# A change to a kernel

A Trainium2 kernel in raw Bass. Each change is traced through the code before it is run; then its result is given, and at the end why.

## The inputs

From the reference program:

~~~python
kernel_name = 'mk_cond_resid_d1_seqx_r2_0828ef'
_drawn_inputs = setup_inputs
def setup_inputs(seed: int=0):
    np.random.seed(seed)
    _w = jnp.asarray
    def _rec_inputs():
        import jax
        import jax.numpy as jnp
        _rk = jax.random.key(seed)
        x = 7.22e-05 + 1 * jax.random.normal(jax.random.fold_in(_rk, 1), (32, 512, 512), jnp.float32)
        _lenS = 512 - jax.random.randint(jax.random.fold_in(_rk, 7), (32,), 0, max(1, 512 // 4) + 1, jnp.int32)
        _lenS2 = 512 - jax.random.randint(jax.random.fold_in(_rk, 8), (32,), 0, max(1, 512 // 4) + 1, jnp.int32)
        fside_BxSxS_0 = 4.13588e-05 + 0.999923 * jax.random.normal(jax.random.fold_in(_rk, 11), (32, 512, 512), jnp.float32)
        itok_B_0_5 = jax.random.randint(jax.random.fold_in(_rk, 12), (32,), 0, 6, jnp.int32)
        return (x, fside_BxSxS_0, itok_B_0_5)
    x, fside_BxSxS_0, itok_B_0_5 = _rec_inputs()
    def _L0_cond_setup():
        import jax, jax.numpy as jnp
        import numpy as np
        B, S, D = (8, 512, 512)
        NUM_STAGES = 6
        key = jax.random.key(seed)
        k1, k2, k3, k4, k5 = jax.random.split(key, 5)
        return {'query': jax.random.normal(k1, (B, S, D), dtype=jnp.float32), 'key': jax.random.normal(k2, (B, S, D), dtype=jnp.float32), 'value': jax.random.normal(k3, (B, S, D), dtype=jnp.float32), 'braak_embed': jax.random.normal(k4, (NUM_STAGES, D), dtype=jnp.float32), 'braak_stages': jax.random.randint(k5, (B,), 0, NUM_STAGES, dtype=jnp.int64)}
    _L0_cond_all = _L0_cond_setup()
    _L0_cond_in = {k: v for k, v in _L0_cond_all.items() if k in ('braak_embed',)}
    del _L0_cond_all
    return {'x': x, 'fside_BxSxS_0': fside_BxSxS_0, 'itok_B_0_5': itok_B_0_5, 'L0_cond_braak_embed': _L0_cond_in['braak_embed']}
def setup_inputs(seed=0):
    import zlib
    import numpy as np
    out = dict(_drawn_inputs(seed))
    spreads = {}
    factors = {}
    for name, (base, spread) in spreads.items():
        noise = np.random.default_rng([zlib.crc32(name.encode()), seed]).standard_normal(out[name].shape)
        drawn = base * np.exp(spread * noise) if base else spread * noise
        out[name] = jnp.asarray(drawn.astype(out[name].dtype))
    for name, factor in factors.items():
        out[name] = (out[name] * factor).astype(out[name].dtype)
    return out
~~~

## The kernel

This version passes the check below.

~~~python
import numpy as np
import concourse.bass as bass
from concourse import mybir
from concourse.alu_op_type import AluOpType as ALU
F32 = mybir.dt.float32
F32R = mybir.dt.float32r
I32 = mybir.dt.int32
ACT = mybir.ActivationFunctionType
AX = mybir.AxisListType
P = 128
Q = 32
EVEN_PORTS, ODD_PORTS = (0, 1), (2, 3)
QUADRANTS = (0, 2, 1, 3)
LEAD_K = 5
LEAD_Q = 2
LEAD_X = 3
LEAD_V = 1
LAG_SUM = 1
LAG_PT = 2
LAG_O = 3
UNROLL = 8
FIRST = 11
def attention(nc, x, f, stage, embed, out):
    B, S, D = x.shape
    C = S // P
    R = S // Q
    N = B * C
    STAGES = embed.shape[0]
    assert S == D == C * P and C == 4 and N % UNROLL == 0
    assert LEAD_K - LEAD_Q >= C - 1 and LEAD_V + LAG_PT >= C - 1
    ROUNDS = (N - LEAD_K - FIRST + 1) // UNROLL
    LAST = N - 1 + LAG_O
    x_rows = x.rearrange("b (i p) d -> b p i d", p=P)
    out_rows = out.rearrange("b (i p) d -> b p i d", p=P)
    v_rows = f.rearrange("b (c p) d -> b p c d", p=P)
    x_blocks = x.rearrange("b (r t) (a n) -> b a t r n", t=Q, a=C)
    f_blocks = f.rearrange("b (r t) (a n) -> b a t r n", t=Q, a=C)
    def sb(name, shape, dt=F32):
        return nc.alloc_sbuf_tensor(name, shape, dt)
    x_sb = sb("x_sb", [P, 2 * C, D])
    v_sb = sb("v_sb", [P, 2, C, D])
    xb_sb = sb("xb_sb", [P, 2, R, P])
    kb_sb = sb("kb_sb", [P, 2, R, P])
    qT_hi = sb("qT_hi", [P, 4, C, P], F32R)
    qT_lo = sb("qT_lo", [P, 4, C, P], F32R)
    kT_hi = sb("kT_hi", [P, 2, C, S], F32R)
    kT_lo = sb("kT_lo", [P, 2, C, S], F32R)
    v_hi = sb("v_hi", [P, 2, C, D], F32R)
    v_lo = sb("v_lo", [P, 2, C, D], F32R)
    p_sb = sb("p_sb", [P, 2, S])
    pb_sb = sb("pb_sb", [P, 4, C, P])
    pT_hi = sb("pT_hi", [P, 2, C, P], F32R)
    pT_lo = sb("pT_lo", [P, 2, C, P], F32R)
    negmax = sb("negmax", [P, 4])
    rowsum = sb("rowsum", [P, 4])
    rowinv = sb("rowinv", [P, 8])
    o_sb = sb("o_sb", [P, 4, D])
    bias = sb("bias", [P, R, B])
    embed_sb = sb("embed_sb", [STAGES, S])
    stage_i = sb("stage_i", [STAGES, C, B], I32)
    stage_f = sb("stage_f", [STAGES, C * B])
    wrap = sb("wrap", [STAGES, C * B])
    onehot = sb("onehot", [STAGES, C * B])
    own_i = sb("own_i", [STAGES, 1], I32)
    own_f = sb("own_f", [STAGES, 1])
    ps_s = [nc.alloc_psum_tensor(f"ps_s{n}", [P, S], F32) for n in range(2)]
    ps_o = [nc.alloc_psum_tensor(f"ps_o{n}", [P, D], F32) for n in range(2)]
    ps_pT = nc.alloc_psum_tensor("ps_pT", [P, C, P], F32)
    ps_q = nc.alloc_psum_tensor("ps_q", [P, C, P], F32)
    ps_k = [nc.alloc_psum_tensor(f"ps_k{n}", [P, S], F32) for n in range(2)]
    ps_bias = ps_o[0]
    sem = nc.alloc_semaphore
    table_loaded = sem("table_loaded")
    own_ready = sem("own_ready")
    setup_step = sem("setup_step")
    onehot_ready = sem("onehot_ready")
    bias_in_psum = sem("bias_in_psum")
    bias_ready = sem("bias_ready")
    x_loaded = [sem(f"x_loaded{n}") for n in range(4)]
    v_loaded = [sem(f"v_loaded{n}") for n in range(2)]
    xb_loaded = [sem(f"xb_loaded{n}") for n in range(2)]
    kb_loaded = [sem(f"kb_loaded{n}") for n in range(2)]
    q_ready = sem("q_ready")
    qT_done = sem("qT_done")
    qhi_done = sem("qhi_done")
    qlo_done = sem("qlo_done")
    kT_done = sem("kT_done")
    khi_done = sem("khi_done")
    klo_done = sem("klo_done")
    vhi_done = sem("vhi_done")
    vlo_done = sem("vlo_done")
    scores_done = sem("scores_done")
    max_done = sem("max_done")
    exp_done = sem("exp_done")
    moved = [sem(f"moved{n}") for n in range(4)]
    pT_done = sem("pT_done")
    phi_done = sem("phi_done")
    plo_done = sem("plo_done")
    inv_done = sem("inv_done")
    values_done = sem("values_done")
    scaled_done = sem("scaled_done")
    out_done = sem("out_done")
    stored = [sem(f"stored{n}") for n in range(2)]
    def wait(eng, s, m, per_round, c):
        if isinstance(m, int):
            if per_round * m + c > 0:
                eng.wait_ge(s, per_round * m + c)
        else:
            assert c > 0, "a wait in a loop starts at zero or below"
            eng.wait_ge(s, m * per_round + c)
    def exists(m, c):
        return 0 <= UNROLL * m + c < N if isinstance(m, int) else True
    def run_steps(eng, step, rounds=ROUNDS, last=LAST):
        for c in range(FIRST):
            step(0, c)
        with eng.Fori(0, rounds) as m:
            for c in range(FIRST, FIRST + UNROLL):
                step(m, c)
        for c in range(FIRST, last + 1 - UNROLL * rounds):
            step(rounds, c)
    def load_x_blocks(queue, m, b, quadrants):
        for a in quadrants:
            queue.dma_start(xb_sb[Q * a:Q * a + Q, b % 2, :, :], x_blocks[2 * m + b, a, :, :, :]
                            ).then_inc(xb_loaded[b % 2], 16)
    def load_key_blocks(queue, m, b, quadrants):
        for a in quadrants:
            queue.dma_start(kb_sb[Q * a:Q * a + Q, b % 2, :, :], f_blocks[2 * m + b, a, :, :, :]
                            ).then_inc(kb_loaded[b % 2], 16)
    with nc.Block() as block:
        @block.sync
        def _(sp):
            def load_x(m, j):
                b, half, slot = 2 * m + j // 2, j % 2, j % 4
                sp.dma_start(x_sb[:, 2 * slot:2 * slot + 2, :], x_rows[b, :, 2 * half:2 * half + 2, :]
                             ).then_inc(x_loaded[slot], 16)
            def load_values(m, b):
                sp.dma_start(v_sb[:, b % 2, :, :], v_rows[2 * m + b, :, :, :]).then_inc(v_loaded[b % 2], 16)
            def store(m, j):
                half = j % 2
                sp.dma_start(out_rows[2 * m + j // 2, :, 2 * half:2 * half + 2, :],
                             o_sb[:, 2 * half:2 * half + 2, :]).then_inc(stored[half], 16)
            def move_probabilities(m, c):
                for a in QUADRANTS:
                    sp.dma_start(pb_sb[Q * a:Q * a + Q, c % 4, :, :], p_sb[:, c % 2, P * a:P * a + P]
                                 ).then_inc(moved[c % 4], 16)
            def count(m, c):
                value = m * UNROLL + c
                if not isinstance(m, int):
                    sp.compute_val(value)
                return value
            def reach(s, n):
                if not isinstance(n, int) or n > 0:
                    sp.wait_ge(s, n)
            def step(m, c):
                b, phase = c // C, c % C
                moves, loads = exists(m, c), exists(m, c + 2 * C)
                j = 2 * b + phase // 2
                stores = phase % 2 == 1 and exists(m, 2 * j - 4)
                all_of_batch, pair_done = count(m, 4 * b + 4), count(m, 2 * j - 2)
                slot_transposed, tile_done = count(m, c - 3), count(m, c + 1)
                if phase == 0 and loads:
                    reach(kT_done, all_of_batch)
                if phase == 2 and loads:
                    reach(qT_done, all_of_batch)
                if phase == 3 and loads:
                    reach(vlo_done, all_of_batch)
                if stores:
                    reach(out_done, pair_done)
                if moves:
                    reach(pT_done, slot_transposed)
                    reach(exp_done, tile_done)
                    move_probabilities(m, c)
                if phase == 0 and loads:
                    load_key_blocks(sp, m, b + 2, EVEN_PORTS)
                if phase == 2 and loads:
                    load_x_blocks(sp, m, b + 2, EVEN_PORTS)
                if phase == 3 and loads:
                    load_values(m, b + 2)
                if stores:
                    store(m, j - 2)
                if phase % 2 == 1 and exists(m, 2 * j + 4):
                    load_x(m, j + 2)
            load_key_blocks(sp, 0, 0, QUADRANTS[:1])
            sp.dma_start(stage_i[:, :, :], stage.rearrange("(n a b) -> n a b", n=1, a=1).broadcast_to([STAGES, C, B])
                         ).then_inc(table_loaded, 16)
            sp.dma_start(embed_sb[:, :], embed).then_inc(table_loaded, 16)
            load_key_blocks(sp, 0, 0, QUADRANTS[1:])
            load_x_blocks(sp, 0, 0, QUADRANTS)
            load_key_blocks(sp, 0, 1, QUADRANTS)
            load_values(0, 0)
            load_x_blocks(sp, 0, 1, QUADRANTS)
            load_x(0, 0)
            load_x(0, 1)
            load_values(0, 1)
            run_steps(sp, step, rounds=ROUNDS - 1, last=N + 3)
            for half in range(2):
                sp.wait_ge(stored[half], 16 * B)
        @block.gpsimd
        def _(pool):
            pool.iota(own_i[:, :], pattern=[[0, 1]], base=0, channel_multiplier=1).then_inc(own_ready, 1)
            def split_values(m, c):
                if not exists(m, c):
                    return
                half, j = c // C % 2, c % C
                wait(pool, vhi_done, m, 8, c + 1)
                pool.tensor_tensor(v_lo[:, half, j, :], v_sb[:, half, j, :], v_hi[:, half, j, :].bitcast(F32),
                                   ALU.subtract).then_inc(vlo_done, 1)
            def add_bias(m, c):
                if not exists(m, c):
                    return
                if c % C == 0:
                    wait(pool, xb_loaded[c // C % 2], m, 64, 64 * (c // 8 + 1))
                half, rows = c // C % 2, slice(c % C * C, c % C * C + C)
                tile = xb_sb[:, half, rows, :]
                pool.tensor_tensor(tile, tile, bias[:, rows, bass.ds(2 * m + c // C, 1)].to_broadcast([P, C, P]),
                                   ALU.add).then_inc(q_ready, 1)
            def result(m, c):
                if not exists(m, c):
                    return
                if c % 2 == 0:
                    wait(pool, x_loaded[c // 2 % 4], m, 16, 16 * (c // 8 + 1))
                wait(pool, scaled_done, m, 8, c + 1)
                pool.tensor_tensor(o_sb[:, c % 4, :], o_sb[:, c % 4, :], x_sb[:, c % 8, :], ALU.add
                                   ).then_inc(out_done, 1)
            def step(m, c):
                add_bias(m, c + LEAD_X)
                split_values(m, c + LEAD_V)
                result(m, c - LAG_O)
            pool.wait_ge(bias_ready, 1)
            for c in range(LEAD_X):
                add_bias(0, c)
            for c in range(LEAD_V):
                split_values(0, c)
            run_steps(pool, step)
        @block.scalar
        def _(act):
            def high_queries(m, c):
                if not exists(m, c):
                    return
                wait(act, qT_done, m, 8, c + 1)
                wait(act, scores_done, m, 8, c - 3)
                act.activation(qT_hi[:, c % 4, :, :], ps_q[:, :, :], ACT.Copy).then_inc(qhi_done, 1)
                if c % C == C - 1 and exists(m, c + 2 * C):
                    load_x_blocks(act, m, c // C + 2, ODD_PORTS)
            def high_keys(m, c):
                if not exists(m, c):
                    return
                b, j = c // C, c % C
                wait(act, kT_done, m, 8, c + 1)
                if j == 0:
                    wait(act, scores_done, m, 8, 4 * (b - 1))
                act.activation(kT_hi[:, b % 2, j, :], ps_k[c % 2][:, :], ACT.Copy).then_inc(khi_done, 1)
                if j == C - 1 and exists(m, c + 2 * C):
                    load_key_blocks(act, m, b + 2, ODD_PORTS)
            def high_values(m, c):
                if not exists(m, c):
                    return
                b, j = c // C, c % C
                if j == 0:
                    wait(act, v_loaded[b % 2], m, 16, 16 * (b // 2 + 1))
                    wait(act, values_done, m, 8, 4 * (b - 1))
                act.activation(v_hi[:, b % 2, j, :], v_sb[:, b % 2, j, :], ACT.Copy).then_inc(vhi_done, 1)
            def high_probabilities(m, c):
                if not exists(m, c):
                    return
                wait(act, pT_done, m, 8, c + 1)
                wait(act, values_done, m, 8, c - 1)
                act.activation(pT_hi[:, c % 2, :, :], ps_pT[:, :, :], ACT.Copy).then_inc(phi_done, 1)
            def exponentials(m, c):
                if not exists(m, c):
                    return
                wait(act, max_done, m, 8, c + 1)
                wait(act, moved[(c - 2) % 4], m, 128, 64 * ((c - 2) // 4 + 1))
                wait(act, inv_done, m, 8, c - 3)
                act.activation(p_sb[:, c % 2, :], ps_s[c % 2][:, :], ACT.Exp, bias=negmax[:, c % 4:c % 4 + 1],
                               accum_out=rowsum[:, c % 4:c % 4 + 1]).then_inc(exp_done, 1)
            def scale(m, c):
                if not exists(m, c):
                    return
                wait(act, values_done, m, 8, c + 1)
                wait(act, inv_done, m, 8, c + 1)
                if c % 2 == 0:
                    wait(act, stored[c // 2 % 2], m, 32, 16 * (c // 4))
                act.activation(o_sb[:, c % 4, :], ps_o[c % 2][:, :], ACT.Copy, scale=rowinv[:, c % 8:c % 8 + 1]
                               ).then_inc(scaled_done, 1)
            def step(m, c):
                exponentials(m, c)
                high_keys(m, c + LEAD_K)
                high_queries(m, c + LEAD_Q)
                high_values(m, c + LEAD_V)
                high_probabilities(m, c - LAG_PT)
                scale(m, c - LAG_O)
            for c in range(3):
                high_keys(0, c)
            high_queries(0, 0)
            high_keys(0, 3)
            high_queries(0, 1)
            high_keys(0, 4)
            for c in range(LEAD_V):
                high_values(0, c)
            run_steps(act, step, rounds=ROUNDS - 1)
        @block.vector
        def _(dve):
            dve.wait_ge(table_loaded, 32)
            dve.tensor_copy(stage_f[:, :], stage_i[:, :, :]).then_inc(setup_step, 1)
            dve.wait_ge(own_ready, 1)
            dve.tensor_copy(own_f[:, :], own_i[:, :]).then_inc(setup_step, 1)
            dve.wait_ge(setup_step, 2)
            dve.tensor_scalar(wrap[:, :], stage_f[:, :], 0.0, float(STAGES), ALU.is_lt, ALU.mult
                              ).then_inc(setup_step, 1)
            dve.wait_ge(setup_step, 3)
            dve.tensor_tensor(stage_f[:, :], stage_f[:, :], wrap[:, :], ALU.add).then_inc(setup_step, 1)
            dve.wait_ge(setup_step, 4)
            dve.tensor_scalar(wrap[:, :], stage_f[:, :], 0.0, float(STAGES - 1), ALU.max, ALU.min
                              ).then_inc(setup_step, 1)
            dve.wait_ge(setup_step, 5)
            dve.tensor_scalar(onehot[:, :], wrap[:, :], own_f[:, 0:1], None, ALU.is_equal
                              ).then_inc(onehot_ready, 1)
            def transpose_keys(m, c):
                if not exists(m, c):
                    return
                b, j = c // C, c % C
                if j == 0:
                    wait(dve, kb_loaded[b % 2], m, 64, 64 * (b // 2 + 1))
                wait(dve, klo_done, m, 8, c - 1)
                dve.transpose(ps_k[c % 2][:, :].rearrange("p (a c t) -> p a c t", a=C, c=C),
                              kb_sb[:, b % 2, :, Q * j:Q * j + Q].rearrange("p (c a) t -> p a c t", a=C)
                              ).then_inc(kT_done, 1)
            def transpose_queries(m, c):
                if not exists(m, c):
                    return
                wait(dve, q_ready, m, 8, c + 1)
                wait(dve, qlo_done, m, 8, c)
                rows = slice(c % C * C, c % C * C + C)
                dve.transpose(ps_q[:, :, :].rearrange("p c (r s) -> p r c s", s=Q),
                              xb_sb[:, c // C % 2, rows, :].rearrange("p r (c u) -> p r c u", u=Q)
                              ).then_inc(qT_done, 1)
            def low(m, c, dst, src, hi, done, hi_done):
                wait(dve, hi_done, m, 8, c + 1)
                dve.tensor_tensor(dst, src, hi.bitcast(F32), ALU.subtract).then_inc(done, 1)
            def low_queries(m, c):
                if exists(m, c):
                    low(m, c, qT_lo[:, c % 4, :, :], ps_q[:, :, :], qT_hi[:, c % 4, :, :], qlo_done, qhi_done)
            def low_keys(m, c):
                if exists(m, c):
                    b, j = c // C % 2, c % C
                    low(m, c, kT_lo[:, b, j, :], ps_k[c % 2][:, :], kT_hi[:, b, j, :], klo_done, khi_done)
            def low_probabilities(m, c):
                if exists(m, c):
                    low(m, c, pT_lo[:, c % 2, :, :], ps_pT[:, :, :], pT_hi[:, c % 2, :, :], plo_done, phi_done)
            def maximum(m, c):
                if not exists(m, c):
                    return
                wait(dve, scores_done, m, 8, c + 1)
                wait(dve, exp_done, m, 8, c - 3)
                dve.reduce_max(negmax[:, c % 4:c % 4 + 1], ps_s[c % 2][:, :], axis=AX.X, negate=True
                               ).then_inc(max_done, 1)
            def inverse(m, c):
                if not exists(m, c):
                    return
                wait(dve, exp_done, m, 8, c + 1)
                wait(dve, scaled_done, m, 8, c - 7)
                dve.reciprocal(rowinv[:, c % 8:c % 8 + 1], rowsum[:, c % 4:c % 4 + 1]).then_inc(inv_done, 1)
            def transpose_probabilities(m, c):
                if not exists(m, c):
                    return
                wait(dve, moved[c % 4], m, 128, 64 * (c // 4 + 1))
                wait(dve, plo_done, m, 8, c)
                dve.transpose(ps_pT[:, :, :].rearrange("p c (j r) -> p r c j", r=C),
                              pb_sb[:, c % 4, :, :].rearrange("p r (c u) -> p r c u", u=Q)).then_inc(pT_done, 1)
            def step(m, c):
                maximum(m, c)
                transpose_keys(m, c + LEAD_K)
                transpose_queries(m, c + LEAD_Q)
                transpose_probabilities(m, c - LAG_PT)
                low_keys(m, c + LEAD_K)
                low_queries(m, c + LEAD_Q)
                low_probabilities(m, c - LAG_PT)
                inverse(m, c - LAG_SUM)
            transpose_keys(0, 0)
            transpose_keys(0, 1)
            low_keys(0, 0)
            dve.wait_ge(bias_in_psum, 1)
            dve.transpose(bias[:, :, :], ps_bias[:, :]).then_inc(bias_ready, 1)
            transpose_keys(0, 2)
            low_keys(0, 1)
            transpose_queries(0, 0)
            transpose_keys(0, 3)
            low_queries(0, 0)
            low_keys(0, 2)
            transpose_queries(0, 1)
            low_keys(0, 3)
            low_queries(0, 1)
            transpose_keys(0, 4)
            low_keys(0, 4)
            run_steps(dve, step)
        @block.tensor
        def _(pe):
            def split_product(bank, lhs_hi, lhs_lo, rhs_hi, rhs_lo, before):
                terms = [t for n in range(C) for t in
                         ((lhs_lo[n], rhs_hi[n]), (lhs_hi[n], rhs_lo[n]), (lhs_hi[n], rhs_hi[n]))]
                for n, (lhs, rhs) in enumerate(terms):
                    before(n)
                    last = pe.matmul(bank, lhs, rhs, start=(n == 0), stop=(n == len(terms) - 1))
                return last
            def scores(m, c):
                if not exists(m, c):
                    return
                b = c // C
                wait(pe, qlo_done, m, 8, c + 1)
                def before(n):
                    if isinstance(m, int) and UNROLL * m + c == 0 and n % 3 == 0:
                        pe.wait_ge(klo_done, n // 3 + 1)
                wait(pe, exp_done, m, 8, c - 1)
                split_product(ps_s[c % 2][:, :],
                              [qT_hi[:, c % 4, n, :] for n in range(C)], [qT_lo[:, c % 4, n, :] for n in range(C)],
                              [kT_hi[:, b % 2, n, :] for n in range(C)], [kT_lo[:, b % 2, n, :] for n in range(C)],
                              before).then_inc(scores_done, 1)
            def values(m, c):
                if not exists(m, c):
                    return
                b = c // C
                wait(pe, plo_done, m, 8, c + 1)
                def before(n):
                    if c % C == 0 and n == 1:
                        wait(pe, vlo_done, m, 8, 4 * (b + 1))
                wait(pe, scaled_done, m, 8, c - 1)
                split_product(ps_o[c % 2][:, :],
                              [pT_hi[:, c % 2, n, :] for n in range(C)], [pT_lo[:, c % 2, n, :] for n in range(C)],
                              [v_hi[:, b % 2, n, :] for n in range(C)], [v_lo[:, b % 2, n, :] for n in range(C)],
                              before
                              ).then_inc(values_done, 1)
            def step(m, c):
                scores(m, c)
                values(m, c - LAG_O)
            pe.wait_ge(onehot_ready, 1)
            pe.matmul(ps_bias[:, :], onehot[:, :], embed_sb[:, :], start=True, stop=True).then_inc(bias_in_psum, 1)
            run_steps(pe, step)
def kernel(**inputs):
    import concourse.bacc as bacc
    from concourse.bass_utils import run_bass_kernel_spmd
    nc = bacc.Bacc("TRN2", target_bir_lowering=False, num_devices=1)
    names = ["x", "fside_BxSxS_0", "itok_B_0_5", "L0_cond_braak_embed"]
    arrays = {f"in_{n}": np.ascontiguousarray(inputs[n]) for n in names}
    args = [nc.dram_tensor(n, a.shape, mybir.dt.from_np(a.dtype), kind="ExternalInput").ap()
            for n, a in arrays.items()]
    out = nc.dram_tensor("out", arrays["in_x"].shape, F32, kind="ExternalOutput").ap()
    attention(nc, *args, out)
    result = run_bass_kernel_spmd(nc, [arrays], core_ids=[0])
    return result.results[0]["out"]
~~~

## The check

Each version is built for the chip and then run in the instruction-level simulator with its race detector on. The run must end, and the outputs must be finite and agree with the reference within bounds. A version can fail by a data race, a semaphore race, a deadlock, NaN or inf, wrong values, a read of memory that it has not written, or a refusal by the build. The simulator fills memory that was never written with NaN and refuses most reads of bytes that still belong to an earlier tile.

## Change 1, to the kernel above

~~~diff
--- before.py
+++ after.py
@@ -9,7 +9,6 @@
 AX = mybir.AxisListType
 P = 128
 Q = 32
-EVEN_PORTS, ODD_PORTS = (0, 1), (2, 3)
 QUADRANTS = (0, 2, 1, 3)
 LEAD_K = 5
 LEAD_Q = 2
@@ -118,14 +117,6 @@
                 step(m, c)
         for c in range(FIRST, last + 1 - UNROLL * rounds):
             step(rounds, c)
-    def load_x_blocks(queue, m, b, quadrants):
-        for a in quadrants:
-            queue.dma_start(xb_sb[Q * a:Q * a + Q, b % 2, :, :], x_blocks[2 * m + b, a, :, :, :]
-                            ).then_inc(xb_loaded[b % 2], 16)
-    def load_key_blocks(queue, m, b, quadrants):
-        for a in quadrants:
-            queue.dma_start(kb_sb[Q * a:Q * a + Q, b % 2, :, :], f_blocks[2 * m + b, a, :, :, :]
-                            ).then_inc(kb_loaded[b % 2], 16)
     with nc.Block() as block:
         @block.sync
         def _(sp):
@@ -133,8 +124,16 @@
                 b, half, slot = 2 * m + j // 2, j % 2, j % 4
                 sp.dma_start(x_sb[:, 2 * slot:2 * slot + 2, :], x_rows[b, :, 2 * half:2 * half + 2, :]
                              ).then_inc(x_loaded[slot], 16)
+            def load_x_blocks(m, b):
+                for a in QUADRANTS:
+                    sp.dma_start(xb_sb[Q * a:Q * a + Q, b % 2, :, :], x_blocks[2 * m + b, a, :, :, :]
+                                 ).then_inc(xb_loaded[b % 2], 16)
             def load_values(m, b):
                 sp.dma_start(v_sb[:, b % 2, :, :], v_rows[2 * m + b, :, :, :]).then_inc(v_loaded[b % 2], 16)
+            def load_key_blocks(m, b, quadrants=QUADRANTS):
+                for a in quadrants:
+                    sp.dma_start(kb_sb[Q * a:Q * a + Q, b % 2, :, :], f_blocks[2 * m + b, a, :, :, :]
+                                 ).then_inc(kb_loaded[b % 2], 16)
             def store(m, j):
                 half = j % 2
                 sp.dma_start(out_rows[2 * m + j // 2, :, 2 * half:2 * half + 2, :],
@@ -171,24 +170,24 @@
                     reach(exp_done, tile_done)
                     move_probabilities(m, c)
                 if phase == 0 and loads:
-                    load_key_blocks(sp, m, b + 2, EVEN_PORTS)
+                    load_key_blocks(m, b + 2)
                 if phase == 2 and loads:
-                    load_x_blocks(sp, m, b + 2, EVEN_PORTS)
+                    load_x_blocks(m, b + 2)
                 if phase == 3 and loads:
                     load_values(m, b + 2)
                 if stores:
                     store(m, j - 2)
                 if phase % 2 == 1 and exists(m, 2 * j + 4):
                     load_x(m, j + 2)
-            load_key_blocks(sp, 0, 0, QUADRANTS[:1])
+            load_key_blocks(0, 0, QUADRANTS[:1])
             sp.dma_start(stage_i[:, :, :], stage.rearrange("(n a b) -> n a b", n=1, a=1).broadcast_to([STAGES, C, B])
                          ).then_inc(table_loaded, 16)
             sp.dma_start(embed_sb[:, :], embed).then_inc(table_loaded, 16)
-            load_key_blocks(sp, 0, 0, QUADRANTS[1:])
-            load_x_blocks(sp, 0, 0, QUADRANTS)
-            load_key_blocks(sp, 0, 1, QUADRANTS)
+            load_key_blocks(0, 0, QUADRANTS[1:])
+            load_x_blocks(0, 0)
+            load_key_blocks(0, 1)
             load_values(0, 0)
-            load_x_blocks(sp, 0, 1, QUADRANTS)
+            load_x_blocks(0, 1)
             load_x(0, 0)
             load_x(0, 1)
             load_values(0, 1)
@@ -240,8 +239,6 @@
                 wait(act, qT_done, m, 8, c + 1)
                 wait(act, scores_done, m, 8, c - 3)
                 act.activation(qT_hi[:, c % 4, :, :], ps_q[:, :, :], ACT.Copy).then_inc(qhi_done, 1)
-                if c % C == C - 1 and exists(m, c + 2 * C):
-                    load_x_blocks(act, m, c // C + 2, ODD_PORTS)
             def high_keys(m, c):
                 if not exists(m, c):
                     return
@@ -250,8 +247,6 @@
                 if j == 0:
                     wait(act, scores_done, m, 8, 4 * (b - 1))
                 act.activation(kT_hi[:, b % 2, j, :], ps_k[c % 2][:, :], ACT.Copy).then_inc(khi_done, 1)
-                if j == C - 1 and exists(m, c + 2 * C):
-                    load_key_blocks(act, m, b + 2, ODD_PORTS)
             def high_values(m, c):
                 if not exists(m, c):
                     return
@@ -285,8 +280,8 @@
                                ).then_inc(scaled_done, 1)
             def step(m, c):
                 exponentials(m, c)
+                high_queries(m, c + LEAD_Q)
                 high_keys(m, c + LEAD_K)
-                high_queries(m, c + LEAD_Q)
                 high_values(m, c + LEAD_V)
                 high_probabilities(m, c - LAG_PT)
                 scale(m, c - LAG_O)
@@ -298,7 +293,7 @@
             high_keys(0, 4)
             for c in range(LEAD_V):
                 high_values(0, c)
-            run_steps(act, step, rounds=ROUNDS - 1)
+            run_steps(act, step)
         @block.vector
         def _(dve):
             dve.wait_ge(table_loaded, 32)
@@ -370,11 +365,11 @@
                               pb_sb[:, c % 4, :, :].rearrange("p r (c u) -> p r c u", u=Q)).then_inc(pT_done, 1)
             def step(m, c):
                 maximum(m, c)
+                transpose_queries(m, c + LEAD_Q)
                 transpose_keys(m, c + LEAD_K)
-                transpose_queries(m, c + LEAD_Q)
                 transpose_probabilities(m, c - LAG_PT)
+                low_queries(m, c + LEAD_Q)
                 low_keys(m, c + LEAD_K)
-                low_queries(m, c + LEAD_Q)
                 low_probabilities(m, c - LAG_PT)
                 inverse(m, c - LAG_SUM)
             transpose_keys(0, 0)
~~~

### Trace

**Step 1. Hunks in order.**
- Constants: `EVEN_PORTS, ODD_PORTS` is removed.
- The two loaders taking a `queue` are removed and redefined inside the `sync` block, both with `sp.dma_start`. They touch `xb_sb`, `kb_sb`, `xb_loaded` and `kb_loaded`.
- SP step: phase 0 loads all four quadrants of `kb_sb`, and phase 2 all four of `xb_sb`. The SP prologue calls only change signature.
- ACT: the loads after `high_queries` and `high_keys` are removed.
- ACT step: `high_queries(m, c + LEAD_Q)` now precedes `high_keys(m, c + LEAD_K)`.
- ACT loop: `rounds` goes from `ROUNDS - 1` to the default `ROUNDS`.
- DVE step: `transpose_queries` precedes `transpose_keys`, and `low_queries` precedes `low_keys`.

**Step 2. Names and sizes.** x is (32, 512, 512), so B=32, C=4 and N=128. The port constants were used only by the four calls rewritten or removed. ACT no longer calls either loader, so no name dangles. No allocation changes.

**Step 3. Does SP guard the two quadrants that ACT used to load?** For keys, `if phase == 0 and loads: reach(kT_done, all_of_batch)` waits for 4b+4, the count after all four transposes that read `kb_sb[:, b % 2]`. At b=0 that is 4, at b=15 it is 64. Only afterwards does SP issue batch b+2 into the same half. For queries, phase 2 waits `qT_done` ≥ 4b+4. Each of those transposes waited on `q_ready`, so Pool's in-place bias writes into that half are finished as well. Both waits were printed and remain, and they cover the whole tile rather than two quadrants.

**Step 4. Load counts.** Four DMAs of 16 give 64 per batch, the number that `64 * (b // 2 + 1)` and `64 * (c // 8 + 1)` expect. Can increments of batch b+2 help satisfy the wait for batch b? They are issued after the transposes of batch b, which themselves follow that wait, directly on DVE for `kb_loaded` and through `q_ready` for `xb_loaded`. The increments therefore do not mix.

**Step 5. Loop ranges.** ROUNDS = (128 − 5 − 11 + 1) // 8 = 14. ACT's loop now covers c = 11 to 122. Inside it `exists` is always true, and the largest index is `high_keys` at 122+5 = 127, which is legal. The former c+8 load guard is gone from ACT, so 14 rounds no longer overreach. The tail with m=14 runs c=11..18, that is 123 to 130, and checks `exists` with integers. SP still runs 13 rounds, up to 114. Its c+8 load test at 122 is valid. Loop wait constants stay positive: `high_queries` at c=13 uses 10, and `high_keys` at c=16 uses 12.

**Step 6. Deadlock from the new order?** DVE step c is now max(c), tQ(c+2), tK(c+5), tP(c−2), lowQ(c+2), lowK(c+5), lowP(c−2), inv(c−1). ACT step c is exp(c), hiQ(c+2), hiK(c+5), hiV, hiP(c−2), scale(c−3). The two agree in order. tQ(c+2) needs `q_ready` c+3, from Pool step c−1, and `qlo_done` c+2, from DVE step c−1. tK(c+5) needs `klo_done` c+4, the count after lowK(c+3), which ran in step c−2. hiK(4b) runs at ACT step 4b−5 and needs `scores_done` 4(b−1), the scores of tile 4b−5, whose queries were split at DVE step 4b−7. Every wait points backwards or to an earlier item of the same step.

**Step 7. Can late loads starve a consumer behind SP's queue?** Keys for b+2 are issued at SP step 4b, after exp(4b). They are needed by tK(4b+8) at DVE step 4b+3. The x blocks go out at SP step 4b+2 and are needed by Pool step 4b+5. Besides `exp_done` c+1 and the load guards of step 3, SP's waits in that span are `pT_done` c−3, met at DVE step c−2, and `out_done` 4b−2 at c=4b+1, met at Pool step 4b. Nothing there waits on the load behind it.

**Step 8. Does `scores` still see complete keys?** `scores` waits only `wait(pe, qlo_done, m, 8, c + 1)`. Its `before` waits on `klo_done` only when the tile number is 0. For tile 4b the reads include `kT_lo[:, b % 2, 3, :]`, written by lowK(4b+3) in DVE step 4b−2. lowQ(4b) is in that same step. Previously lowK came first, so `qlo_done` ≥ 4b+1 covered it, with the assertion `LEAD_K - LEAD_Q >= C - 1` exactly met at 3. Now lowQ(4b) increments before lowK(4b+3) is issued. For tile 4, `qlo_done` can reach 5 while `kT_lo[:, 1, 3, :]` is unwritten, so this edge alone is lost.

**Step 9. Is there another edge?** The PE order is `scores(m, c)` then `values(m, c - LAG_O)`. Before scores(4b), PE step 4b−1 runs values(4b−4), which first does `wait(pe, plo_done, m, 8, c + 1)`, here ≥ 4b−3. That count comes from lowP(4b−4), run in DVE step 4b−2, after lowK(4b+3) in the same step. For tile 4: values(0) sits in PE step 3 and waits `plo_done` 1. lowP(0) runs in DVE step 2, behind lowK(7). For the middle tile 64: values(60) waits for lowP(60), in step 62, behind lowK(67). For the last batch's tile 124: values(120) waits for lowP(120), in step 122, behind lowK(127). The Trainium skill's TensorE page says DVE is strict FIFO and that matmuls start and complete in order. Its VectorE page says the next DVE op does not start until the pipe empties. The keys are the moving operand, so an early LDWEIGHTS does not touch them.

`kT_hi` follows because lowK itself waits `khi_done`. Tiles 1 to 3 of batch 0 follow scores(0), which waits `klo_done` up to 4. The lost edge is thus replaced in every batch.

**Step 10. Reuse of the split tiles and banks.** hiQ(c+2) waits `scores_done` c−1, covering the previous reader of slot (c+2)%4. hiK at j=0 waits the end of batch b−2, and lowK follows `khi_done`. `ps_q` is rewritten only after `qlo_done` c, which follows ACT's read through `qhi_done`. `ps_k[c % 2]` is rewritten only after `klo_done` c−1, the split of tile c−2. The eight PSUM tensors of 2 KiB each have a bank, so the swap creates no shared-bank access. The prologues of ACT and DVE keep their matching order.

**Step 11. Weighing.** The riskiest access is scores(4b) reading `kT_lo` slot 3 after the swap. It is closed by `wait(pe, plo_done, m, 8, c + 1)` in the preceding `values`, since lowP comes after `low_keys` in the DVE step. The moved loads are closed by the `kT_done` and `qT_done` waits. A pass is forecast, with a data race on `kT_lo` as the remaining risk.

Verdict before the run: it passes the check (chance of passing: 90 in 100).

### Result

The version passed the check.

## Why change 1 passed

A near version deadlocked:

~~~text
DeadlockException: Deadlock detected!
simulate(): machine quiescent with 30 timeline(s) still parked — deadlock:
  core 0 I-107: parked on SemWait { wait: SyncWait { sync_type: semaphore, id: 127, ant_name: Some("exp_done"), wait_mode: sem_ge_imm, wait_value: Some(5), wait_reg: None }, receive_overhead_ns: 0 }
  core 0 I-1434: parked on SemWait { wait: SyncWait { sync_type: semaphore, id: 114, ant_name: Some("kb_loaded0"), wait_mode: sem_ge_imm, wait_value: Some(128), wait_reg: None }, receive_overhead_ns: 11 }
[cut]
~~~

From that version to this one (the hunks that bear on the fault; 5 others are left out):

~~~diff
--- before.py
+++ after.py
@@ -134,6 +125,14 @@
                 sp.dma_start(x_sb[:, 2 * slot:2 * slot + 2, :], x_rows[b, :, 2 * half:2 * half + 2, :]
                              ).then_inc(x_loaded[slot], 16)
+            def load_x_blocks(m, b):
+                for a in QUADRANTS:
+                    sp.dma_start(xb_sb[Q * a:Q * a + Q, b % 2, :, :], x_blocks[2 * m + b, a, :, :, :]
+                                 ).then_inc(xb_loaded[b % 2], 16)
             def load_values(m, b):
                 sp.dma_start(v_sb[:, b % 2, :, :], v_rows[2 * m + b, :, :, :]).then_inc(v_loaded[b % 2], 16)
+            def load_key_blocks(m, b, quadrants=QUADRANTS):
+                for a in quadrants:
+                    sp.dma_start(kb_sb[Q * a:Q * a + Q, b % 2, :, :], f_blocks[2 * m + b, a, :, :, :]
+                                 ).then_inc(kb_loaded[b % 2], 16)
             def store(m, j):
                 half = j % 2
@@ -172,7 +171,7 @@
                     move_probabilities(m, c)
                 if phase == 0 and loads:
-                    load_key_blocks(sp, m, b + 2, EVEN_PORTS)
+                    load_key_blocks(m, b + 2)
                 if phase == 2 and loads:
-                    load_x_blocks(sp, m, b + 2, EVEN_PORTS)
+                    load_x_blocks(m, b + 2)
                 if phase == 3 and loads:
                     load_values(m, b + 2)
@@ -282,21 +281,9 @@
             def step(m, c):
                 exponentials(m, c)
+                high_queries(m, c + LEAD_Q)
                 high_keys(m, c + LEAD_K)
-                high_queries(m, c + LEAD_Q)
                 high_values(m, c + LEAD_V)
                 high_probabilities(m, c - LAG_PT)
                 scale(m, c - LAG_O)
-                if c % C == 2:
-                    half_loads_k(m, c)
-                if c % C == 1:
-                    half_loads_x(m, c)
-            def half_loads_k(m, c):
-                k = (c + LEAD_K) // C * C + C - 1 if (c + LEAD_K) % C == C - 1 else (c + LEAD_K) // C * C - 1
-                if exists(m, k + 2 * C) :
-                    load_key_blocks(act, m, k // C + 2, ODD_PORTS)
-            def half_loads_x(m, c):
-                k = (c + LEAD_Q) // C * C + C - 1 if (c + LEAD_Q) % C == C - 1 else (c + LEAD_Q) // C * C - 1
-                if k >= 0 and exists(m, k + 2 * C) :
-                    load_x_blocks(act, m, k // C + 2, ODD_PORTS)
             for c in range(3):
                 high_keys(0, c)
~~~

Moving all four quadrant loads to SP could break a batch's load count, and reordering DVE could expose unwritten keys.

The load count is exact. SP phase 0 calls `load_key_blocks(m, b + 2)` with the default `QUADRANTS`, so each batch adds 4 × 16 = 64. `reach(kT_done, all_of_batch)` keeps those writes behind the four transposes that read that half.

The near version lost a load. Its ACT key loads ran only in steps, when `c % C == 2`. Step 2 gives k = 2 + 5 = 7, which loads batch 3. Batch 2 needs k = 3, but `high_keys(0, 3)` runs in the ACT prologue, outside any step. `kb_loaded0` therefore held 64 + 2 × 16 = 96, while `transpose_keys(0, 8)` waits for 128. That is likely I-1434. DVE stops in step 3, so `maximum` of tile 4 never runs and `exp_done` cannot reach 5, where I-107 is parked. In the original kernel the load stood inside `high_keys`, so the prologue call issued it.

The reorder holds because `values` of tile 4b−4 waits on `plo_done` before `scores` of tile 4b. That count comes from `low_probabilities`, issued after `low_keys` of tile 4b+3 in the same DVE step. These rules come from the code; the VectorE queue's strict FIFO comes from the Trainium skill.

The trace in hindsight. The forecast was right. Steps 3 and 4 close the load counts, and step 9 closes the lost key edge; the recounted numbers hold: 14 rounds, tail 123 to 130, and `low_probabilities` of tile 120 with `low_keys` of tile 127 in DVE step 122. Step 9 quotes the pipe-empty rule without the VectorE page's qualifiers: an op that is not held may start earlier, and the drain is no data-visibility fence. The step also leans on strict FIFO order. The pass settles, for the simulator, that the swapped order races nowhere and that all loads arrive; whether the same-engine order suffices on a chip is not run. No step rested on left-out lines.

To carry over. When loads move between queues or from a helper into a step function, recount each semaphore's increments per batch, including tiles handled in a prologue outside the steps. When two producers swap order, find which later wait still covers the one that now comes second.
